# A change to a kernel

A Trainium2 kernel in raw Bass for eight cores. Each change is traced through the code before it is run; then its result is given, and at the end why.

## The inputs

From the reference program:

~~~python
kernel_name = 'mk_seq_preln_d1_jaxref_1024_004a15'
def setup_inputs(seed: int = 0):
    np.random.seed(seed)
    _w = jnp.asarray
    def _L0_attn_setup():
        import jax, jax.numpy as jnp
        import numpy as np
        key = jax.random.key(seed)
        ks = jax.random.split(key, 6)
        B, S, E, N, D = (2, 2048, 1024, 16, 64)
        x = jax.random.normal(ks[0], (B, S, E), dtype=jnp.float32)
        proj_weight = jax.random.normal(ks[1], (E, N, D), dtype=jnp.float32) / jnp.sqrt(float(E))
        attn_weight = jax.random.normal(ks[2], (N, D, D), dtype=jnp.float32) * 0.02
        value_weight = jax.random.normal(ks[3], (N, D, D), dtype=jnp.float32) * 0.02
        lim = 1.0 / np.sqrt(E)
        out_w = jax.random.uniform(ks[4], (E, E), dtype=jnp.float32, minval=-lim, maxval=lim)
        out_b = jax.random.uniform(ks[5], (E,), dtype=jnp.float32, minval=-lim, maxval=lim)
        return {'x': x, 'proj_weight': proj_weight, 'attn_weight': attn_weight, 'value_weight': value_weight, 'out_w': out_w, 'out_b': out_b}
    _L0_attn_in = _L0_attn_setup()
    def _L0_ffn_setup():
        import jax, jax.numpy as jnp
        import numpy as np
        HIDDEN = 1024
        INNER = 4096
        def _weight_quant(w):
            scale = 1.0 / jnp.clip(jnp.mean(jnp.abs(w)), 1e-05)
            wq = jnp.clip(jnp.round(w * scale), -1.0, 1.0) / scale
            return w + jax.lax.stop_gradient(wq - w)
        def _act_quant(x):
            scale = 127.0 / jnp.clip(jnp.max(jnp.abs(x), axis=-1, keepdims=True), 1e-05)
            xq = jnp.clip(jnp.round(x * scale), -128.0, 127.0) / scale
            return x + jax.lax.stop_gradient(xq - x)
        def _bitlinear(x, w):
            return jnp.einsum('bsi,oi->bso', _act_quant(x), _weight_quant(w))
        key = jax.random.key(seed)
        k0, k1, k2, k3 = jax.random.split(key, 4)
        x = jax.random.normal(k0, (4, 2048, HIDDEN), dtype=jnp.float32)
        w_gate = jax.random.normal(k1, (INNER, HIDDEN), dtype=jnp.float32) / np.sqrt(HIDDEN)
        w_up = jax.random.normal(k2, (INNER, HIDDEN), dtype=jnp.float32) / np.sqrt(HIDDEN)
        w_down = jax.random.normal(k3, (HIDDEN, INNER), dtype=jnp.float32) / np.sqrt(INNER)
        return {'x': x, 'w_gate': w_gate, 'w_up': w_up, 'w_down': w_down}
    _L0_ffn_in = _L0_ffn_setup()
    _d = {
        "L0_attn_x": _L0_attn_in["x"],
        "L0_attn_proj_weight": _L0_attn_in["proj_weight"],
        "L0_attn_attn_weight": _L0_attn_in["attn_weight"],
        "L0_attn_value_weight": _L0_attn_in["value_weight"],
        "L0_attn_out_w": _L0_attn_in["out_w"],
        "L0_attn_out_b": _L0_attn_in["out_b"],
        "L0_ffn_w_gate": _L0_ffn_in["w_gate"],
        "L0_ffn_w_up": _L0_ffn_in["w_up"],
        "L0_ffn_w_down": _L0_ffn_in["w_down"],
    }
    _x0 = _d["L0_attn_x"]
    _d["L0_attn_x"] = jax.random.normal(jax.random.fold_in(jax.random.key(seed), 1), (4, 4096, 1024), dtype=_x0.dtype)
    del _x0
    return _d
~~~

## The kernel

This version passes the check below. Parts that the changes do not touch are left out, as marked.

~~~python
import numpy as np
import concourse.bass as bass
import concourse.mybir as mybir
from concourse.bass_utils import run_bass_kernel_spmd
from contextlib import ExitStack
F32 = mybir.dt.float32
BF16 = mybir.dt.bfloat16
F8 = mybir.dt.float8e4
ALU = mybir.AluOpType
AFT = mybir.ActivationFunctionType
AX = mybir.AxisListType
M23 = 1.5 * 2.0**23
S, E = 4096, 1024
SEQ = 2048
INNER = 4096
NP = 8
NB = 8
NT = 32
NRC = 32
NBK = 32
NIT = NBK * NRC
NBT = NIT // 2
NTT = SEQ // 128
NIB = INNER // 512
NCH = 24
FIRST = ([("q", 0, k) for k in range(4)] +
         [("ws",), ("mht",), ("mhb",), ("mt", 0), ("mb", 0)])
JOB_AFTER = {}
for _p in range(1, NP):
    _jobs = [("q", _p, k) for k in range(4)] + [("mt", _p), ("mb", _p)]
    for _k, _j in enumerate(_jobs):
        JOB_AFTER[64 * (_p - 1) + 20 + 4 * _k] = _j
for _k in range(16):
    JOB_AFTER[64 * 7 + 6 + 3 * _k] = ("w", _k // 2, _k % 2)
JOB_NO = {j: i for i, j in enumerate(FIRST + [JOB_AFTER[t] for t in sorted(JOB_AFTER)])}
def stored_before(s):
    return sum(1 for u in range(s) if u % 8 >= 2 and u % 4 == s % 4)
def tile_after(s):
    if s < 0 or s % 2:
        return None
    r = 4 * (s // 8 + 1) + (s % 8) // 2
    return r if r < NT else None
TR_NO = {("x", 0): 0}
# ... lines 44 to 49 left out
def build_program():
    nc = bass.Bass("TRN2", target_bir_lowering=False)
    x_full = nc.dram_tensor("x_full", [S, E], F32, kind="ExternalInput").ap()
    pw_h = nc.dram_tensor("pw", [E, E], F32, kind="ExternalInput").ap()
    awp_h = nc.dram_tensor("awp", [8 * 128, 64], F32, kind="ExternalInput").ap()
    vwt_h = nc.dram_tensor("vwt", [8 * 128, 64], F32, kind="ExternalInput").ap()
    owT_h = nc.dram_tensor("owT", [E, E], F32, kind="ExternalInput").ap()
    ob_h = nc.dram_tensor("ob", [1, E], F32, kind="ExternalInput").ap()
    wgT_h = nc.dram_tensor("wgT", [E, INNER], F32, kind="ExternalInput").ap()
    wuT_h = nc.dram_tensor("wuT", [E, INNER], F32, kind="ExternalInput").ap()
    wdT_h = nc.dram_tensor("wdT", [INNER, E], F32, kind="ExternalInput").ap()
    id32_h = nc.dram_tensor("id32", [128, 128], F32, kind="ExternalInput").ap()
    idbf_h = nc.dram_tensor("idbf", [128, 128], BF16, kind="ExternalInput").ap()
    msk_h = nc.dram_tensor("msk", [8, 16], F32, kind="ExternalInput").ap()
    y_h = nc.dram_tensor("y", [SEQ, E], F32, kind="ExternalOutput").ap()
    h_d = nc.dram_tensor("h_d", [NP, 128, 2, S], BF16, kind="Internal").ap()
    at_d = nc.dram_tensor("at_d", [NTT, 128, NP, 2, 128], BF16, kind="Internal").ap()
    rc_d = nc.dram_tensor("rc_d", [NBK, 2, 512], F32, kind="Internal").ap()
    wgq_h = nc.dram_tensor("wgq", [128, NIB, 8, 512], F8, kind="Internal").ap()
    wuq_h = nc.dram_tensor("wuq", [128, NIB, 8, 512], F8, kind="Internal").ap()
    wdq_h = nc.dram_tensor("wdq", [128, 32, E], F8, kind="Internal").ap()
    def w_chunk(c):
        if c < 8:
            return wgT_h[c * 128:(c + 1) * 128, :]
        if c < 16:
            return wuT_h[(c - 8) * 128:(c - 7) * 128, :]
        if c < 24:
            return wdT_h[(c - 16) * 512:(c - 15) * 512, :].rearrange("(t q) n -> q t n", q=128)
        return owT_h[(c - 24) * 512:(c - 23) * 512, :].rearrange("(t q) n -> q t n", q=128)
    es = ExitStack()
    sem = lambda n: es.enter_context(nc.semaphore(n))
    def alloc(st, n, s, d):
        return st.enter_context(nc.sbuf_tensor(n, s, d))
    def psum(st, n, d=F32, w=512):
        return st.enter_context(nc.psum_tensor(n, [128, w], d))
    id32 = alloc(es, "id32s", [128, 128], F32)
    idb = alloc(es, "idb", [128, 128], BF16)
    ones32 = alloc(es, "ones32", [128, 128], F32)
# ... lines 88 to 90 left out
    asum = alloc(es, "asum", [128, 48], F32)
    asum3 = alloc(es, "asum3", [128, 3], F32)
    wbar = alloc(es, "wbar", [128, 3], F32)
    sw = alloc(es, "sw", [128, 3], F32)
    m23 = alloc(es, "m23", [128, 2], F32)
    mhp = alloc(es, "mhp", [128, NP, NB], F32)
    mh = alloc(es, "mh", [128, NP], F32)
    mhB = alloc(es, "mhB", [128, 16], F32)
    mx = alloc(es, "mx", [8, 2], F32)
    mrhs = alloc(es, "mrhs", [8, 16], F32)
    mq = alloc(es, "mq", [128, 4], F32)
# ... lines 102 to 109 left out
    raw = alloc(at, "raw", [128, 2, 4096], F32)
# ... lines 111 to 120 left out
        pw_hi = alloc(p1, "pw_hi", [128, 8, E], BF16)
        pw_lo = alloc(p1, "pw_lo", [128, 8, E], BF16)
# ... lines 123 to 140 left out
        ps = [psum(p2, f"ps{i}") for i in range(4)]
# ... lines 142 to 144 left out
        pm = psum(p2, "pm")
# ... lines 146 to 166 left out
    f_fo = alloc(ff, "f_fo", [128, 2], F32)
    f_gu = alloc(ff, "f_gu", [128, INNER], F32)
    f_wd = alloc(ff, "f_wd", [128, 32, E], F8)
    pf_g = [psum(ff, f"pf_g{i}") for i in range(2)]
    pf_u = [psum(ff, f"pf_u{i}") for i in range(2)]
    pf_t = [psum(ff, f"pf_t{i}", BF16, 1024) for i in range(2)]
    pf_d = [psum(ff, f"pf_d{i}") for i in range(2)]
    ff.close()
    def x_row(i):
        return (xr if i % 4 < 2 else xr2)[:, i % 2, :]
    d_c = sem("d_c"); v_c = sem("v_c"); d_bd = sem("d_bd"); g_bd0 = sem("g_bd0")
    g_bd = sem("g_bd")
    d_xa = [sem(f"d_xa{i}") for i in range(4)]
    d_pw = [sem(f"d_pw{i}") for i in range(8)]
    a_pw = sem("a_pw"); g_pw = sem("g_pw")
    v_var = sem("v_var"); a_std = sem("a_std"); v_ln = sem("v_ln"); a_hi = sem("a_hi")
    v_lo = sem("v_lo"); t_tr = sem("t_tr"); a_ht = sem("a_ht"); v_lt = sem("v_lt")
    t_h = sem("t_h"); a_hh = sem("a_hh"); v_hl = sem("v_hl")
    d_hs = [sem(f"d_hs{i}") for i in range(4)]
    d_raw = [sem("d_raw0"), sem("d_raw1")]; a_wa = sem("a_wa")
    v_as = sem("v_as"); v_mh = sem("v_mh"); t_ms = sem("t_ms"); v_ms = sem("v_ms")
    d_hb = [sem("d_hb0"), sem("d_hb1")]
    d_vt = [sem("d_vt0"), sem("d_vt1")]
    t_s = sem("t_s"); a_e = sem("a_e"); v_wl = sem("v_wl"); t_av = sem("t_av")
# ... lines 191 to 197 left out
    d_wg = [sem(f"d_wg{i}") for i in range(NIB)]
    d_wu = [sem(f"d_wu{i}") for i in range(NIB)]
    d_wd = [sem(f"d_wd{i}") for i in range(4)]
    f_var = sem("f_var"); f_std = sem("f_std"); f_xqd = sem("f_xqd")
    f_tr = sem("f_tr"); f_te = sem("f_te")
    f_g = sem("f_g"); f_si = sem("f_si"); f_u = sem("f_u"); f_gud = sem("f_gud")
    f_gqd = sem("f_gqd"); f_dn = sem("f_dn"); f_y = sem("f_y")
    d_y = [sem(f"d_y{i}") for i in range(4)]
    job_bank = {("q", 0, k): ps[k] for k in range(4)}
    pm_before, last = {}, None
    for j in JOB_NO:
        if j not in job_bank:
            pm_before[j] = last
            last = j
    def h_part(s, l):
        if s % 8 < 2:
            return hb[:, s % 8, l, (s // 8) * 512:(s // 8 + 1) * 512]
        return hst[:, s % 4, l, :]
    blk = es.enter_context(nc.Block())
    @blk.sync
    def _(sy):
        def load_x(r):
            if r >= 4:
                sy.wait_ge(v_ln, r - 3)
            sy.dma_start(out=xa[:, r % 4, :],
                         in_=x_full[r * 128:(r + 1) * 128, :]).then_inc(d_xa[r % 4], 16)
        sy.dma_start(out=idb[:], in_=idbf_h).then_inc(d_c, 16)
        for k in range(8):
            if k % 2 == 0:
                load_x(k // 2)
            sy.dma_start(out=raw[:, k // 4, (k % 4) * E:(k % 4 + 1) * E],
                         in_=pw_h[k * 128:(k + 1) * 128, :]).then_inc(d_pw[k], 16)
        sy.dma_start(out=id32[:], in_=id32_h).then_inc(d_c, 16)
        sy.dma_start(out=msk[:], in_=msk_h).then_inc(d_c, 16)
        sy.wait_ge(g_bd0, 1)
        for k, src in ((0, awp_h), (1, vwt_h)):
            sv = src.rearrange("(p t d) e -> t d p e", p=NP, t=2)
            for t in range(2):
                sy.dma_start(out=bdf[64 * t:64 * t + 64, k, :, 64 * t:64 * t + 64],
                             in_=sv[t]).then_inc(d_bd, 16)
        for s in range(-1, 64):
            if tile_after(s + 1) is not None:
                r = tile_after(s + 1)
                if r == 4:
                    load_x(4)
                    load_x(5)
                if r + 2 < NT:
                    load_x(r + 2)
            if s >= 8 and s % 2 == 0 and (s - 8) // 2 < NCH:
                c = (s - 8) // 2
                if c < 2:
                    sy.wait_ge(a_pw, 8)
                    sy.wait_ge(g_pw, 8)
                else:
                    sy.wait_ge(a_wa, 2 * c - 2)
                sy.dma_start(out=raw[:, c % 2, :], in_=w_chunk(c)).then_inc(d_raw[c % 2], 16)
        def load_hb(p):
            sy.dma_start(out=hb[:, p % 2], in_=h_d[p]).then_inc(d_hb[p % 2], 16)
        def turn_h(p):
            for l in range(2):
                src = hb[:, p, l, :] if p < 2 else h_d[p, :, l, :]
                sy.dma_start_transpose(out=vv[p % 2][:, l], in_=src).then_inc(d_vt[p % 2], 16)
        def load_raw(c):
            if c < 2:
                sy.wait_ge(a_wa, 48)
            elif c < NCH + 2:
                sy.wait_ge(a_tq, c - 1)
            sy.dma_start(out=raw[:, c % 2, :], in_=w_chunk(c)).then_inc(d_raw[c % 2], 16)
        sy.wait_ge(v_hl, 58)
        sy.wait_ge(v_ln, NT)
        turn_h(0)
# ... lines 269 to 334 left out
            sy.wait_ge(f_op, 2 * (i - 1))
            sy.dma_start(out=atl[:, i % 2], in_=at_d[i]).then_inc(d_atl[i % 2], 16)
    @blk.gpsimd
    def _(gp):
        gp.memset(bdf[:], 0.0)
        gp.drain().then_inc(g_bd0, 1)
        for k in range(8):
            src = raw[:, k // 4, (k % 4) * E:(k % 4 + 1) * E]
            gp.wait_ge(a_pw, k + 1)
            gp.tensor_tensor(pw_lo[:, k, :], src, pw_hi[:, k, :],
                             ALU.subtract).then_inc(g_pw, 1)
        gp.wait_ge(d_bd, 64)
        for k in range(2):
            gp.tensor_copy(bd[:, 2 * k], bdf[:, k])
        gp.drain()
        for k in range(2):
            gp.tensor_tensor(bd[:, 2 * k + 1], bdf[:, k], bd[:, 2 * k], ALU.subtract)
        gp.drain().then_inc(g_bd, 1)
        for s in range(64):
            b, p = s // 8, s % 8
            if p < 2:
                continue
            gp.wait_ge(v_hl, s + 1)
            gp.dma_start(out=h_d[p, :, :, b * 512:(b + 1) * 512],
                         in_=hst[:, s % 4]).then_inc(d_hs[s % 4], 16)
        def store_ternary(c):
            m, k = c // 8, c % 2
            gp.wait_ge(a_tq, c + 1)
            if c < 16:
                dst = (wgq_h, wuq_h)[m][:, :, c % 8, :]
                gp.dma_start(out=dst, in_=qb[:, k, :].rearrange("q (b n) -> q b n", n=512)
                             ).then_inc(o_wq[k], 16)
            else:
                t0 = 4 * (c - 16)
                gp.dma_start(out=wdq_h[:, t0:t0 + 4, :],
                             in_=qb[:, k, :].rearrange("q (b n) -> q b n", n=E)
                             ).then_inc(o_wq[k], 16)
        def split_ow(c):
            k, t0 = c % 2, 4 * (c - NCH)
            gp.wait_ge(d_raw[k], 16 * (NCH // 2 + c // 2 + 1))
            buf = raw[:, k, :].rearrange("q (t n) -> q t n", n=E)
            for t in range(4):
                for e in (0, 512):
                    gp.tensor_copy(ow_hi[:, t0 + t, e:e + 512], buf[:, t, e:e + 512])
                    gp.drain()
                    gp.tensor_tensor(ow_lo[:, t0 + t, e:e + 512], buf[:, t, e:e + 512],
                                     ow_hi[:, t0 + t, e:e + 512], ALU.subtract)
            gp.drain().then_inc(g_ow, 1)
        def x_bias(i):
            gp.wait_ge(d_x[i % 4], 16 * (i // 4 + 1))
            gp.tensor_tensor(x_row(i), x_row(i), obb[:], ALU.add).then_inc(g_xb, 1)
# ... lines 386 to 417 left out
    def _(te):
        def transpose_tile(r):
            k = r % 2
            te.wait_ge(v_lo, r + 1)
            if r >= 2:
                te.wait_ge(a_ht, r - 1)
                te.wait_ge(v_lt, r - 1)
            for c in range(8):
                te.transpose(pth[k][:, c * 128:(c + 1) * 128],
                             lhi[:, k, c * 128:(c + 1) * 128], idb[:])
            for c in range(8):
                mm = te.transpose(ptl[k][:, c * 128:(c + 1) * 128],
                                  llo[:, k, c * 128:(c + 1) * 128], idb[:])
            mm.then_inc(t_tr, 1)
        def job(kind, p=0, k=0):
            j = (kind, p, k)[:{"q": 3, "w": 3, "mt": 2, "mb": 2}.get(kind, 1)]
            if j not in job_bank:
                if pm_before[j] is not None:
                    te.wait_ge(v_ms, JOB_NO[pm_before[j]] + 1)
            elif kind == "q":
                te.wait_ge(a_ht, NT)
                te.wait_ge(v_lt, NT)
            out = job_bank.get(j, pm)
            h = hb[:, p % 2]
            if kind == "q":
                if p == 0:
                    te.wait_ge(g_bd, 1)
                    te.wait_ge(v_hl, 57)
                elif k == 0 and p >= 2:
                    te.wait_ge(d_hb[p % 2], 16 * (p // 2))
                for i, (al, hl) in enumerate(((0, 0), (0, 1), (1, 0))):
                    mm = te.matmul(out[:], bd[:, al, p, :], h[:, hl, k * 512:(k + 1) * 512],
                                   start=(i == 0), stop=(i == 2))
            elif kind == "w":
                te.wait_ge(g_ow, 2)
                for i, (vl, o) in enumerate(((2, ow_hi), (2, ow_lo), (3, ow_hi))):
                    mm = te.matmul(out[:], bd[:, vl, p, :], o[:, p, k * 512:(k + 1) * 512],
                                   start=(i == 0), stop=(i == 2))
            elif kind == "mt":
                te.wait_ge(v_ms, JOB_NO["q", p, 3] + 1)
                mm = te.transpose(pm[0:4, 0:128], mq[:], id32[:])
            elif kind == "mb":
                mm = te.matmul(pm[:, 0:8], ones32[0:4, :], mrhs[0:4, 0:8],
                               start=True, stop=True)
            elif kind == "ws":
                te.wait_ge(v_as, 1)
                mm = te.matmul(pm[:, 0:3], ones32[:], asum3[:], start=True, stop=True)
            elif kind == "mht":
                te.wait_ge(v_mh, 1)
                mm = te.transpose(pm[0:8, 0:128], mh[:], id32[:])
            else:
                mm = te.matmul(pm[:, 0:16], ones32[0:8, :], mrhs[:], start=True, stop=True)
            mm.then_inc(t_ms, 1)
        te.wait_ge(d_c, 48)
        for r in range(4):
            transpose_tile(r)
        for s in range(64):
            b, p = s // 8, s % 8
            if p == 0:
                te.wait_ge(a_ht, 4 * b + 4)
                te.wait_ge(v_lt, 4 * b + 4)
            if s >= 4:
                te.wait_ge(v_hl, s - 3)
            for j, (w, l) in enumerate(((pw_hi, lnT_hi), (pw_hi, lnT_lo), (pw_lo, lnT_hi))):
                for c in range(8):
                    if s == 0 and j == 0:
                        te.wait_ge(g_pw, c + 1)
                    mm = te.matmul(ph[s % 4][:], w[:, c, p * 128:(p + 1) * 128],
                                   l[:, b % 2, c, :], start=(j == 0 and c == 0),
                                   stop=(j == 2 and c == 7))
            mm.then_inc(t_h, 1)
            if tile_after(s) is not None:
                transpose_tile(tile_after(s))
            if 57 <= s < 61:
                job("q", 0, s - 57)
        te.wait_ge(v_hl, 64)
        for j in FIRST[4:]:
            job(*j)
        def scores(it):
            p, sc, rc = it // 128, (it // 32) % 4, it % 32
            if it % 128 == 0:
                te.wait_ge(v_ms, JOB_NO["q", p, 3] + 1)
            if it >= 2:
                te.wait_ge(a_e, 2 * (it - 1))
            h, q = hb[:, p % 2], qq[p % 2]
            for j, (hl, ql) in enumerate(((0, 0), (0, 1), (1, 0))):
                for hx in range(2):
                    mm = te.matmul(ps[2 * (it % 2) + hx][:],
                                   h[64 * hx:64 * hx + 64, hl, rc * 128:(rc + 1) * 128],
                                   q[64 * hx:64 * hx + 64, ql, sc * 512:(sc + 1) * 512],
                                   start=(j == 0), stop=(j == 2), tile_position=(64 * hx, 0))
                    if j == 2:
                        mm.then_inc(t_s, 1)
        w16 = w32.bitcast(BF16)
        def value(it, w, vl, first=False, last=False):
            n, rc, v = it // 32, it % 32, vv[(it // 128) % 2]
            for g in range(4):
                te.matmul(av[n % 2][32 * g:32 * g + 32, :], v[:, vl, rc, 32 * g:32 * g + 32],
                          w[g // 2], start=(first and rc == 0), stop=(last and rc == 31),
                          tile_position=(0, 32 * g))
        def batch(t):
# ... lines 519 to 535 left out
            for i, it in enumerate(its):
                for g, w in enumerate((whi[i][0], wl[i][0], whi[i][1], wl[i][1])):
                    mm = te.matmul(psm[32 * g:32 * g + 32, :], onesb[:], w,
                                   start=(it % 32 == 0), stop=(it % 32 == 31),
                                   tile_position=(0, 32 * g))
            mm.then_inc(t_av, 1)
        scores(0)
        scores(1)
        for t in range(NBT):
            if t + 1 < NBT:
                scores(2 * t + 2)
                scores(2 * t + 3)
            batch(t)
            if t in JOB_AFTER:
                job(*JOB_AFTER[t])
        def out_proj(i):
            te.wait_ge(d_atl[i % 2], 16 * (i // 2 + 1))
            for eh in range(2):
                if i == 0:
                    te.wait_ge(v_at, NBK - 1)
                    te.wait_ge(v_ms, len(JOB_NO))
                    te.wait_ge(g_ow, 2)
                else:
# ... lines 559 to 561 left out
                for j, (al, o) in enumerate(((0, ow_hi), (0, ow_lo), (1, ow_hi))):
                    for p in range(NP):
                        mm = te.matmul(pf_d[eh][:], atl[:, i % 2, p, al, :],
                                       o[:, p, eh * 512:(eh + 1) * 512],
                                       start=(j == 0 and p == 0), stop=(j == 2 and p == 7))
                mm.then_inc(f_op, 1)
        def x_transpose(i):
            k = TR_NO["x", i]
            te.wait_ge(f_xqd, i + 1)
            if k >= 2:
                te.wait_ge(f_te, k - 1)
            else:
                te.wait_ge(v_sm, NBK)
                te.wait_ge(v_at, NBK)
            for c in range(8):
                mm = te.transpose(pf_t[k % 2][:, c * 128:(c + 1) * 128],
                                  f_xq[:, c * 128:(c + 1) * 128], idb[:])
            mm.then_inc(f_tr, 1)
        out_proj(0)
        for i in range(NTT + 1):
# ... lines 582 to 585 left out
            if i < NTT:
                te.wait_ge(f_te, TR_NO["x", i] + 1)
                for ib in range(NIB):
# ... lines 589 to 593 left out
                    for c in range(8):
                        mm = te.matmul(pf_g[n % 2][:], f_xT[:, i % 2, c * 128:(c + 1) * 128],
                                       f_wg[:, ib, c], start=(c == 0), stop=(c == 7))
                    mm.then_inc(f_g, 1)
                    if i == 0:
                        te.wait_ge(d_wu[ib], 16)
                    if n >= 2:
                        te.wait_ge(f_gud, n - 1)
                    for c in range(8):
                        mm = te.matmul(pf_u[n % 2][:], f_xT[:, i % 2, c * 128:(c + 1) * 128],
                                       f_wu[:, ib, c], start=(c == 0), stop=(c == 7))
                    mm.then_inc(f_u, 1)
            if i + 1 < NTT:
                x_transpose(i + 1)
            if i >= 1:
                j = i - 1
                for c in range(4):
# ... lines 611 to 613 left out
                    for ic in range(8):
                        o = c * 1024 + ic * 128
                        mm = te.transpose(pf_t[k % 2][:, ic * 128:(ic + 1) * 128],
                                          f_gq[:, o:o + 128], idb[:])
                    mm.then_inc(f_tr, 1)
                for eh in range(2):
                    te.wait_ge(f_x1, 2 * min(j + 2, NTT - 1) + eh + 1)
                    if j:
                        te.wait_ge(f_y, 2 * (j - 1) + eh + 1)
                    for ic in range(32):
                        if eh == 0 and ic % 8 == 0:
                            te.wait_ge(f_te, TR_NO["g", j, ic // 8] + 1)
                            if j == 0:
                                te.wait_ge(d_wd[ic // 8], 16)
                        mm = te.matmul(pf_d[eh][:], f_gT[:, ic * 128:(ic + 1) * 128],
                                       f_wd[:, ic, eh * 512:(eh + 1) * 512],
                                       start=(ic == 0), stop=(ic == 31))
                    mm.then_inc(f_dn, 1)
    @blk.scalar
    def _(ac):
        def split_pw(k):
            ac.wait_ge(d_pw[k], 16)
            ac.copy(pw_hi[:, k, :], raw[:, k // 4, (k % 4) * E:(k % 4 + 1) * E]
                    ).then_inc(a_pw, 1)
        def std_hi(r):
            k = r % 2
            ac.wait_ge(v_var, r + 1)
            ac.activation(sd[:, k:k + 1], mv[:, k, 1:2], AFT.Sqrt, bias=eps_t[:, 0:1],
                          scale=1.0).then_inc(a_std, 1)
            ac.wait_ge(v_ln, r + 1)
            if r >= 2:
                ac.wait_ge(t_tr, r - 1)
            ac.copy(lhi[:, k, :], lnt[:, k, :]).then_inc(a_hi, 1)
        def tile_hi(r):
            b, t = r // 4, r % 4
            ac.wait_ge(t_tr, r + 1)
            ac.copy(lnT_hi[:, b % 2, :, t * 128:(t + 1) * 128],
                    pth[r % 2][:].rearrange("q (c n) -> q c n", n=128)).then_inc(a_ht, 1)
        ac.wait_ge(v_c, 1)
        for r in range(4):
            split_pw(2 * r)
            split_pw(2 * r + 1)
            std_hi(r)
            if r:
                tile_hi(r - 1)
        tile_hi(3)
        for s in range(-1, 64):
            if tile_after(s + 1) is not None:
                std_hi(tile_after(s + 1))
            if s < 0:
                continue
            ac.wait_ge(t_h, s + 1)
            if s % 8 >= 2 and stored_before(s):
                ac.wait_ge(d_hs[s % 4], 16 * stored_before(s))
            ac.copy(h_part(s, 0), ph[s % 4][:]).then_inc(a_hh, 1)
            if tile_after(s) is not None:
                tile_hi(tile_after(s))
            if 12 <= s < 60:
                u = s - 12
                c, o = u // 2, (u % 2) * 2048
                ac.wait_ge(d_raw[c % 2], 16 * (c // 2 + 1))
                buf = raw[:, c % 2, o:o + 2048]
                ac.activation(buf, buf, AFT.Abs, accum_out=asum[:, u:u + 1]).then_inc(a_wa, 1)
        for it in range(NIT):
            p, sc = it // 128, (it // 32) % 4
            for hx in range(2):
                if it % 128 == 0 and hx == 0:
                    ac.wait_ge(v_ms, JOB_NO["mb", p] + 1)
                ac.wait_ge(t_s, 2 * it + hx + 1)
                if it >= 4:
# ... lines 684 to 705 left out
        def std(i):
            ac.wait_ge(f_var, i + 1)
            ac.activation(f_c[:, 0:1], f_mv[:, 1:2], AFT.Sqrt, bias=eps_t[:, 0:1],
                          scale=1.0).then_inc(f_std, 1)
        def x_evac(i):
            k = TR_NO["x", i]
            ac.wait_ge(f_tr, k + 1)
            if i >= 2:
                ac.wait_ge(f_u, (i - 1) * NIB)
            ac.copy(f_xT[:, i % 2, :], pf_t[k % 2][:]).then_inc(f_te, 1)
        std(0)
        x_evac(0)
        for i in range(NTT + 1):
# ... lines 719 to 730 left out
            if i >= 1:
                j = i - 1
                for c in range(4):
                    k = TR_NO["g", j, c]
                    ac.wait_ge(f_tr, k + 1)
                    if j:
                        ac.wait_ge(f_dn, 2 * j)
                    ac.copy(f_gT[:, c * 1024:(c + 1) * 1024], pf_t[k % 2][:]).then_inc(f_te, 1)
    @blk.vector
    def _(v):
        v.memset(eps_t[:], 1e-5)
        v.memset(m23[:, 0:1], M23)
        v.memset(m23[:, 1:2], -M23)
        v.memset(onesb[:], 1.0)
        v.memset(ones32[:], 1.0)
        v.drain().then_inc(v_c, 1)
        def norm(r):
            k = r % 2
            v.wait_ge(d_xa[r % 4], 16 * (r // 4 + 1))
            v.bn_stats(bn[:, k, 0:6], xa[:, r % 4, 0:512])
            v.bn_stats(bn[:, k, 6:12], xa[:, r % 4, 512:1024])
            v.drain()
            v.bn_aggr(mv[:, k, :], bn[:, k, :])
            v.drain().then_inc(v_var, 1)
            v.wait_ge(a_std, r + 1)
            v.reciprocal(rs[:, k:k + 1], sd[:, k:k + 1])
            v.drain()
            if r >= 2:
                v.wait_ge(a_hi, r - 1)
            v.tensor_scalar(lnt[:, k, :], xa[:, r % 4, :], mv[:, k, 0:1], rs[:, k:k + 1],
                            ALU.subtract, ALU.mult)
            v.drain().then_inc(v_ln, 1)
        def norm_lo(r):
            k = r % 2
            v.wait_ge(a_hi, r + 1)
            if r >= 2:
                v.wait_ge(t_tr, r - 1)
            v.tensor_tensor(llo[:, k, :], lnt[:, k, :], lhi[:, k, :],
                            ALU.subtract).then_inc(v_lo, 1)
        def tile_lo(r):
            b, t = r // 4, r % 4
            v.wait_ge(t_tr, r + 1)
            v.tensor_copy(lnT_lo[:, b % 2, :, t * 128:(t + 1) * 128],
                          ptl[r % 2][:].rearrange("q (c n) -> q c n", n=128)).then_inc(v_lt, 1)
        def maxima(np_):
            v.reduce_max(mx[0:np_, :], pm[0:np_, 0:128].rearrange("q (t d) -> q t d", t=2),
                         axis=AX.X)
            v.drain()
            mr = mrhs[0:np_, 0:2 * np_].rearrange("q (j t) -> q t j", t=2)
            mk = msk[0:np_, 0:2 * np_].rearrange("q (j t) -> q t j", t=2)
            for t in range(2):
                v.tensor_scalar(mr[:, t, :], mk[:, t, :], mx[0:np_, t:t + 1], None, ALU.mult)
        def job(kind, p=0, k=0):
            j = (kind, p, k)[:{"q": 3, "w": 3, "mt": 2, "mb": 2}.get(kind, 1)]
            v.wait_ge(t_ms, JOB_NO[j] + 1)
            bank = job_bank.get(j, pm)
            if kind == "w":
                hi = ow_hi[:, p, k * 512:(k + 1) * 512]
                v.tensor_copy(hi, bank[:])
                v.drain()
                v.tensor_tensor(ow_lo[:, p, k * 512:(k + 1) * 512], bank[:], hi, ALU.subtract)
            elif kind == "q":
                hi = qq[p % 2][:, 0, k * 512:(k + 1) * 512]
                v.tensor_copy(hi, bank[:])
                v.reduce_max(mq[:, k:k + 1], bank[:], axis=AX.X, apply_absolute_value=True)
                v.drain()
                v.tensor_tensor(qq[p % 2][:, 1, k * 512:(k + 1) * 512], bank[:], hi,
                                ALU.subtract)
            elif kind == "mt":
                maxima(4)
            elif kind == "mb":
                src = pm[:, 0:8].rearrange("q (j t) -> q t j", t=2)
                to = cb[:, p % 2, :].rearrange("q (j t) -> q t j", t=2)
                for t in range(2):
                    v.tensor_scalar(to[:, t, :], src[:, t, :],
                                    mhB[:, 2 * p + t:2 * p + t + 1], None, ALU.mult)
            elif kind == "ws":
                v.tensor_scalar(wbar[:], pm[:, 0:3], 1.0 / (E * INNER), 1e-5,
                                ALU.mult, ALU.max)
                v.drain()
                v.reciprocal(sw[:], wbar[:])
            elif kind == "mht":
                maxima(8)
            else:
                v.tensor_scalar(mhB[:], pm[:, 0:16], -1.01, None, ALU.mult)
            v.drain().then_inc(v_ms, 1)
        for r in range(4):
            norm(r)
            norm_lo(r)
            if r:
                tile_lo(r - 1)
        tile_lo(3)
        for s in range(-1, 64):
            r = tile_after(s + 1)
            if r is not None:
                norm(r)
            if s >= 0:
                b, p = s // 8, s % 8
                v.wait_ge(a_hh, s + 1)
                v.reduce_max(mhp[:, p, b:b + 1], h_part(s, 0), axis=AX.X,
                             apply_absolute_value=True)
                v.tensor_tensor(h_part(s, 1), ph[s % 4][:], h_part(s, 0),
                                ALU.subtract).then_inc(v_hl, 1)
            if r is not None:
                norm_lo(r)
            if tile_after(s) is not None:
                tile_lo(tile_after(s))
            if 58 <= s < 62:
                job("q", 0, s - 58)
        v.wait_ge(a_wa, 48)
        v.reduce_sum(asum3[:], asum[:].rearrange("q (m c) -> q m c", m=3), axis=AX.X)
        v.drain().then_inc(v_as, 1)
        v.reduce_max(mh[:], mhp[:], axis=AX.X)
        v.drain().then_inc(v_mh, 1)
        for j in FIRST[4:]:
            job(*j)
        w16 = w32.bitcast(BF16)
        def low(it):
            k = it % 4
            v.wait_ge(a_e, 2 * it + 2)
            if it >= 4:
                v.wait_ge(t_av, it // 2 - 1)
            v.tensor_tensor(wlo[:, k, :], w32[:, k, :], w16[:, k, 1::2],
                            ALU.subtract).then_inc(v_wl, 1)
        def sums_out(n):
            v.wait_ge(t_av, 16 * n + 16)
            v.tensor_copy(sums[:], psm[:]).then_inc(v_sm, 1)
        def recips(n):
            v.wait_ge(d_t, 64 * (n + 1))
            tv = t16[:].rearrange("q (h l c) -> q h l c", h=2, l=2)
            rv = rcp[:].rearrange("q (h c) -> q h c", h=2)
            v.tensor_tensor(rv, tv[:, :, 0, :], tv[:, :, 1, :], ALU.add)
            v.drain()
            v.reciprocal(rcp[:], rcp[:])
            v.drain().then_inc(v_rc, 1)
        def normed(n):
            v.wait_ge(d_rb, 32 * (n + 1))
            if n:
                v.wait_ge(g_ah, n)
            v.tensor_tensor(at32[:], av[n % 2][:], rbc[:],
                            ALU.mult).then_inc(v_at, 1)
        for t in range(NBT):
            n, bt = t // 16, t % 16
            low(2 * t)
            low(2 * t + 1)
            if n and bt == 0:
                sums_out(n - 1)
            if n and bt == 3:
                recips(n - 1)
            if n and bt == 7:
                normed(n - 1)
            if t - 1 in JOB_AFTER:
                job(*JOB_AFTER[t - 1])
        def x_one(i):
            v.wait_ge(g_xb, i + 1)
            for eh in range(2):
                v.wait_ge(f_op, 2 * i + eh + 1)
                xd = x_row(i)[:, eh * 512:(eh + 1) * 512]
                v.tensor_tensor(xd, xd, pf_d[eh][:], ALU.add).then_inc(f_x1, 1)
            v.drain()
        def stats(i):
            if i:
                v.wait_ge(f_std, i)
            xt = x_row(i)
            v.bn_stats(f_bn[:, 0:6], xt[:, 0:512])
            v.bn_stats(f_bn[:, 6:12], xt[:, 512:1024])
            v.drain()
            v.bn_aggr(f_mv[:], f_bn[:])
            v.drain().then_inc(f_var, 1)
            v.tensor_scalar(f_d[:], xt, f_mv[:, 0:1], None, ALU.subtract)
            v.drain()
            v.reduce_max(f_c[:, 1:2], f_d[:], axis=AX.X, apply_absolute_value=True)
        def quant_rows(i):
# ... lines 904 to 919 left out
            if i:
                v.wait_ge(f_tr, TR_NO["x", i - 1] + 1)
            v.tensor_scalar(f_xq[:], f_d[:], -M23, None, ALU.add).then_inc(f_xqd, 1)
        def result(j):
            for eh in range(2):
                v.wait_ge(f_dn, 2 * j + eh + 1)
                xd = x_row(j)[:, eh * 512:(eh + 1) * 512]
                v.scalar_tensor_tensor(xd, pf_d[eh][:], f_fo[:, j % 2:j % 2 + 1], xd,
                                       ALU.mult, ALU.add).then_inc(f_y, 1)
        sums_out(NBK - 1)
        recips(NBK - 1)
# ... lines 931 to 934 left out
        for i in range(NTT):
# ... lines 936 to 939 left out
            for ib in range(NIB):
# ... lines 941 to 944 left out
                v.tensor_tensor(gu, f_sg[:, n % 2, :], pf_u[n % 2][:],
                                ALU.mult).then_inc(f_gud, 1)
                v.drain()
                v.reduce_max(f_mx[:, ib:ib + 1], gu, axis=AX.X, apply_absolute_value=True)
# ... lines 949 to 995 left out
    id32 = np.eye(128, dtype=np.float32)
# ... lines 997 to 1012 left out
~~~

## The check

Each version is built for the chip and then run in the instruction-level simulator with its race detector on. The run must end, and the outputs must be finite and agree with the reference within bounds. A version can fail by a data race, a semaphore race, a deadlock, NaN or inf, wrong values, a read of memory that it has not written, or a refusal by the build. The simulator fills memory that was never written with NaN and refuses most reads of bytes that still belong to an earlier tile.

## Change 1, to the kernel above

~~~diff
--- before.py
+++ after.py
@@ -24,8 +24,8 @@
 NIB = INNER // 512
 NCH = 24
 FIRST = ([("q", 0, k) for k in range(4)] +
-         [("ws",), ("mht",), ("mhb",), ("mt", 0), ("mb", 0)])
-JOB_AFTER = {}
+         [("mht", 0), ("mhb", 0), ("mt", 0), ("ws",), ("mb", 0)])
+JOB_AFTER = {1: ("mht", 1), 3: ("mhb", 1)}
 for _p in range(1, NP):
     _jobs = [("q", _p, k) for k in range(4)] + [("mt", _p), ("mb", _p)]
     for _k, _j in enumerate(_jobs):
@@ -174,10 +174,10 @@
     ff.close()
     def x_row(i):
         return (xr if i % 4 < 2 else xr2)[:, i % 2, :]
-    d_c = sem("d_c"); v_c = sem("v_c"); d_bd = sem("d_bd"); g_bd0 = sem("g_bd0")
+    d_id = sem("d_id"); d_c = sem("d_c"); v_c = sem("v_c"); d_bd = sem("d_bd"); g_bd0 = sem("g_bd0")
     g_bd = sem("g_bd")
     d_xa = [sem(f"d_xa{i}") for i in range(4)]
-    d_pw = [sem(f"d_pw{i}") for i in range(8)]
+    d_pw = [sem(f"d_pw{i}") for i in range(16)]
     a_pw = sem("a_pw"); g_pw = sem("g_pw")
     v_var = sem("v_var"); a_std = sem("a_std"); v_ln = sem("v_ln"); a_hi = sem("a_hi")
     v_lo = sem("v_lo"); t_tr = sem("t_tr"); a_ht = sem("a_ht"); v_lt = sem("v_lt")
@@ -204,6 +204,8 @@
     f_gqd = sem("f_gqd"); f_dn = sem("f_dn"); f_y = sem("f_y")
     d_y = [sem(f"d_y{i}") for i in range(4)]
     job_bank = {("q", 0, k): ps[k] for k in range(4)}
+    job_bank.update({("mht", 0): ps[0], ("mhb", 0): ps[1], ("mt", 0): ps[2], ("ws",): ps[0],
+                     ("mb", 0): ps[3]})
     pm_before, last = {}, None
     for j in JOB_NO:
         if j not in job_bank:
@@ -221,12 +223,13 @@
                 sy.wait_ge(v_ln, r - 3)
             sy.dma_start(out=xa[:, r % 4, :],
                          in_=x_full[r * 128:(r + 1) * 128, :]).then_inc(d_xa[r % 4], 16)
-        sy.dma_start(out=idb[:], in_=idbf_h).then_inc(d_c, 16)
-        for k in range(8):
-            if k % 2 == 0:
-                load_x(k // 2)
-            sy.dma_start(out=raw[:, k // 4, (k % 4) * E:(k % 4 + 1) * E],
-                         in_=pw_h[k * 128:(k + 1) * 128, :]).then_inc(d_pw[k], 16)
+        sy.dma_start(out=idb[:], in_=idbf_h).then_inc(d_id, 16)
+        for r in range(4):
+            load_x(r)
+        for o in (0, 512):
+            for k in range(8):
+                sy.dma_start(out=raw[:, k // 4, (k % 4) * E + o:(k % 4) * E + o + 512],
+                             in_=pw_h[k * 128:(k + 1) * 128, o:o + 512]).then_inc(d_pw[k + o // 64], 16)
         sy.dma_start(out=id32[:], in_=id32_h).then_inc(d_c, 16)
         sy.dma_start(out=msk[:], in_=msk_h).then_inc(d_c, 16)
         sy.wait_ge(g_bd0, 1)
@@ -246,8 +249,8 @@
             if s >= 8 and s % 2 == 0 and (s - 8) // 2 < NCH:
                 c = (s - 8) // 2
                 if c < 2:
-                    sy.wait_ge(a_pw, 8)
-                    sy.wait_ge(g_pw, 8)
+                    sy.wait_ge(a_pw, 16)
+                    sy.wait_ge(g_pw, 16)
                 else:
                     sy.wait_ge(a_wa, 2 * c - 2)
                 sy.dma_start(out=raw[:, c % 2, :], in_=w_chunk(c)).then_inc(d_raw[c % 2], 16)
@@ -338,11 +341,12 @@
     def _(gp):
         gp.memset(bdf[:], 0.0)
         gp.drain().then_inc(g_bd0, 1)
-        for k in range(8):
-            src = raw[:, k // 4, (k % 4) * E:(k % 4 + 1) * E]
-            gp.wait_ge(a_pw, k + 1)
-            gp.tensor_tensor(pw_lo[:, k, :], src, pw_hi[:, k, :],
-                             ALU.subtract).then_inc(g_pw, 1)
+        for u in range(16):
+            k, o = u % 8, (u // 8) * 512
+            gp.wait_ge(a_pw, u + 1)
+            gp.tensor_tensor(pw_lo[:, k, o:o + 512],
+                             raw[:, k // 4, (k % 4) * E + o:(k % 4) * E + o + 512],
+                             pw_hi[:, k, o:o + 512], ALU.subtract).then_inc(g_pw, 1)
         gp.wait_ge(d_bd, 64)
         for k in range(2):
             gp.tensor_copy(bd[:, 2 * k], bdf[:, k])
@@ -430,19 +434,21 @@
                                   llo[:, k, c * 128:(c + 1) * 128], idb[:])
             mm.then_inc(t_tr, 1)
         def job(kind, p=0, k=0):
-            j = (kind, p, k)[:{"q": 3, "w": 3, "mt": 2, "mb": 2}.get(kind, 1)]
+            j = (kind, p, k)[:{"ws": 1, "q": 3, "w": 3}.get(kind, 2)]
             if j not in job_bank:
                 if pm_before[j] is not None:
                     te.wait_ge(v_ms, JOB_NO[pm_before[j]] + 1)
             elif kind == "q":
                 te.wait_ge(a_ht, NT)
                 te.wait_ge(v_lt, NT)
+            elif kind != "ws":
+                te.wait_ge(v_ms, JOB_NO[j])
             out = job_bank.get(j, pm)
             h = hb[:, p % 2]
             if kind == "q":
                 if p == 0:
                     te.wait_ge(g_bd, 1)
-                    te.wait_ge(v_hl, 57)
+                    te.wait_ge(v_hl, 25)
                 elif k == 0 and p >= 2:
                     te.wait_ge(d_hb[p % 2], 16 * (p // 2))
                 for i, (al, hl) in enumerate(((0, 0), (0, 1), (1, 0))):
@@ -455,20 +461,20 @@
                                    start=(i == 0), stop=(i == 2))
             elif kind == "mt":
                 te.wait_ge(v_ms, JOB_NO["q", p, 3] + 1)
-                mm = te.transpose(pm[0:4, 0:128], mq[:], id32[:])
+                mm = te.transpose(out[0:4, 0:128], mq[:], id32[:])
             elif kind == "mb":
-                mm = te.matmul(pm[:, 0:8], ones32[0:4, :], mrhs[0:4, 0:8],
+                mm = te.matmul(out[:, 0:8], ones32[0:4, :], mrhs[0:4, 0:8],
                                start=True, stop=True)
             elif kind == "ws":
                 te.wait_ge(v_as, 1)
-                mm = te.matmul(pm[:, 0:3], ones32[:], asum3[:], start=True, stop=True)
+                mm = te.matmul(out[:, 0:3], ones32[:], asum3[:], start=True, stop=True)
             elif kind == "mht":
-                te.wait_ge(v_mh, 1)
-                mm = te.transpose(pm[0:8, 0:128], mh[:], id32[:])
+                te.wait_ge(v_mh, p + 1)
+                mm = te.transpose(out[0:8, 0:128], mh[:], id32[:])
             else:
-                mm = te.matmul(pm[:, 0:16], ones32[0:8, :], mrhs[:], start=True, stop=True)
+                mm = te.matmul(out[:, 0:16], ones32[0:8, :], mrhs[:], start=True, stop=True)
             mm.then_inc(t_ms, 1)
-        te.wait_ge(d_c, 48)
+        te.wait_ge(d_id, 16)
         for r in range(4):
             transpose_tile(r)
         for s in range(64):
@@ -481,22 +487,33 @@
             for j, (w, l) in enumerate(((pw_hi, lnT_hi), (pw_hi, lnT_lo), (pw_lo, lnT_hi))):
                 for c in range(8):
                     if s == 0 and j == 0:
+                        te.wait_ge(a_pw, c + 1)
+                    if s == 0 and j == 2:
                         te.wait_ge(g_pw, c + 1)
+                    if s == 4 and j == 0 and c == 0:
+                        te.wait_ge(g_pw, 16)
                     mm = te.matmul(ph[s % 4][:], w[:, c, p * 128:(p + 1) * 128],
                                    l[:, b % 2, c, :], start=(j == 0 and c == 0),
                                    stop=(j == 2 and c == 7))
             mm.then_inc(t_h, 1)
             if tile_after(s) is not None:
                 transpose_tile(tile_after(s))
-            if 57 <= s < 61:
-                job("q", 0, s - 57)
-        te.wait_ge(v_hl, 64)
-        for j in FIRST[4:]:
-            job(*j)
+            if 55 <= s < 59:
+                job("q", 0, s - 55)
+            elif s == 59:
+                te.wait_ge(d_c, 32)
+                job("mht", 0)
+            elif s == 60:
+                job("mhb", 0)
+            elif s == 61:
+                job("mt", 0)
+                job("ws")
+            elif s == 62:
+                job("mb", 0)
         def scores(it):
             p, sc, rc = it // 128, (it // 32) % 4, it % 32
             if it % 128 == 0:
-                te.wait_ge(v_ms, JOB_NO["q", p, 3] + 1)
+                te.wait_ge(v_ms, JOB_NO["q", p, 3] + 1 if p else JOB_NO["mb", 0] + 1)
             if it >= 2:
                 te.wait_ge(a_e, 2 * (it - 1))
             h, q = hb[:, p % 2], qq[p % 2]
@@ -541,6 +558,7 @@
             mm.then_inc(t_av, 1)
         scores(0)
         scores(1)
+        te.wait_ge(v_hl, 64)
         for t in range(NBT):
             if t + 1 < NBT:
                 scores(2 * t + 2)
@@ -631,10 +649,11 @@
                     mm.then_inc(f_dn, 1)
     @blk.scalar
     def _(ac):
-        def split_pw(k):
-            ac.wait_ge(d_pw[k], 16)
-            ac.copy(pw_hi[:, k, :], raw[:, k // 4, (k % 4) * E:(k % 4 + 1) * E]
-                    ).then_inc(a_pw, 1)
+        def split_pw(u):
+            k, o = u % 8, (u // 8) * 512
+            ac.wait_ge(d_pw[u], 16)
+            ac.copy(pw_hi[:, k, o:o + 512],
+                    raw[:, k // 4, (k % 4) * E + o:(k % 4) * E + o + 512]).then_inc(a_pw, 1)
         def std_hi(r):
             k = r % 2
             ac.wait_ge(v_var, r + 1)
@@ -651,9 +670,10 @@
                     pth[r % 2][:].rearrange("q (c n) -> q c n", n=128)).then_inc(a_ht, 1)
         ac.wait_ge(v_c, 1)
         for r in range(4):
-            split_pw(2 * r)
-            split_pw(2 * r + 1)
             std_hi(r)
+            if r >= 2:
+                for u in range(4 * r - 8, 4 * r - 4):
+                    split_pw(u)
             if r:
                 tile_hi(r - 1)
         tile_hi(3)
@@ -668,6 +688,9 @@
             ac.copy(h_part(s, 0), ph[s % 4][:]).then_inc(a_hh, 1)
             if tile_after(s) is not None:
                 tile_hi(tile_after(s))
+            if s < 2:
+                for u in range(4 * s + 8, 4 * s + 12):
+                    split_pw(u)
             if 12 <= s < 60:
                 u = s - 12
                 c, o = u // 2, (u % 2) * 2048
@@ -743,8 +766,9 @@
         v.memset(m23[:, 1:2], -M23)
         v.memset(onesb[:], 1.0)
         v.memset(ones32[:], 1.0)
+        v.memset(mhp[:], 0.0)
         v.drain().then_inc(v_c, 1)
-        def norm(r):
+        def moments(r):
             k = r % 2
             v.wait_ge(d_xa[r % 4], 16 * (r // 4 + 1))
             v.bn_stats(bn[:, k, 0:6], xa[:, r % 4, 0:512])
@@ -752,6 +776,8 @@
             v.drain()
             v.bn_aggr(mv[:, k, :], bn[:, k, :])
             v.drain().then_inc(v_var, 1)
+        def norm(r):
+            k = r % 2
             v.wait_ge(a_std, r + 1)
             v.reciprocal(rs[:, k:k + 1], sd[:, k:k + 1])
             v.drain()
@@ -760,6 +786,10 @@
             v.tensor_scalar(lnt[:, k, :], xa[:, r % 4, :], mv[:, k, 0:1], rs[:, k:k + 1],
                             ALU.subtract, ALU.mult)
             v.drain().then_inc(v_ln, 1)
+        def max_h():
+            v.drain()
+            v.reduce_max(mh[:], mhp[:], axis=AX.X)
+            v.drain().then_inc(v_mh, 1)
         def norm_lo(r):
             k = r % 2
             v.wait_ge(a_hi, r + 1)
@@ -772,8 +802,8 @@
             v.wait_ge(t_tr, r + 1)
             v.tensor_copy(lnT_lo[:, b % 2, :, t * 128:(t + 1) * 128],
                           ptl[r % 2][:].rearrange("q (c n) -> q c n", n=128)).then_inc(v_lt, 1)
-        def maxima(np_):
-            v.reduce_max(mx[0:np_, :], pm[0:np_, 0:128].rearrange("q (t d) -> q t d", t=2),
+        def maxima(np_, bank):
+            v.reduce_max(mx[0:np_, :], bank[0:np_, 0:128].rearrange("q (t d) -> q t d", t=2),
                          axis=AX.X)
             v.drain()
             mr = mrhs[0:np_, 0:2 * np_].rearrange("q (j t) -> q t j", t=2)
@@ -781,7 +811,7 @@
             for t in range(2):
                 v.tensor_scalar(mr[:, t, :], mk[:, t, :], mx[0:np_, t:t + 1], None, ALU.mult)
         def job(kind, p=0, k=0):
-            j = (kind, p, k)[:{"q": 3, "w": 3, "mt": 2, "mb": 2}.get(kind, 1)]
+            j = (kind, p, k)[:{"ws": 1, "q": 3, "w": 3}.get(kind, 2)]
             v.wait_ge(t_ms, JOB_NO[j] + 1)
             bank = job_bank.get(j, pm)
             if kind == "w":
@@ -797,33 +827,51 @@
                 v.tensor_tensor(qq[p % 2][:, 1, k * 512:(k + 1) * 512], bank[:], hi,
                                 ALU.subtract)
             elif kind == "mt":
-                maxima(4)
+                maxima(4, bank)
             elif kind == "mb":
-                src = pm[:, 0:8].rearrange("q (j t) -> q t j", t=2)
+                src = bank[:, 0:8].rearrange("q (j t) -> q t j", t=2)
                 to = cb[:, p % 2, :].rearrange("q (j t) -> q t j", t=2)
                 for t in range(2):
                     v.tensor_scalar(to[:, t, :], src[:, t, :],
                                     mhB[:, 2 * p + t:2 * p + t + 1], None, ALU.mult)
             elif kind == "ws":
-                v.tensor_scalar(wbar[:], pm[:, 0:3], 1.0 / (E * INNER), 1e-5,
+                v.tensor_scalar(wbar[:], bank[:, 0:3], 1.0 / (E * INNER), 1e-5,
                                 ALU.mult, ALU.max)
                 v.drain()
                 v.reciprocal(sw[:], wbar[:])
             elif kind == "mht":
-                maxima(8)
+                maxima(8, bank)
             else:
-                v.tensor_scalar(mhB[:], pm[:, 0:16], -1.01, None, ALU.mult)
+                v.tensor_scalar(mhB[:], bank[:, 0:16], -1.01, None, ALU.mult)
             v.drain().then_inc(v_ms, 1)
+        moments(0)
+        norm(0)
         for r in range(4):
-            norm(r)
+            if r < 3:
+                moments(r + 1)
             norm_lo(r)
+            if r < 3:
+                norm(r + 1)
             if r:
                 tile_lo(r - 1)
         tile_lo(3)
         for s in range(-1, 64):
             r = tile_after(s + 1)
             if r is not None:
+                moments(r)
                 norm(r)
+            if s == 60:
+                job("mht", 0)
+            elif s == 61:
+                v.wait_ge(a_wa, 48)
+                v.reduce_sum(asum3[:], asum[:].rearrange("q (m c) -> q m c", m=3), axis=AX.X)
+                v.drain().then_inc(v_as, 1)
+                job("mhb", 0)
+            elif s == 62:
+                job("mt", 0)
+                job("ws")
+            elif s == 63:
+                job("mb", 0)
             if s >= 0:
                 b, p = s // 8, s % 8
                 v.wait_ge(a_hh, s + 1)
@@ -835,15 +883,10 @@
                 norm_lo(r)
             if tile_after(s) is not None:
                 tile_lo(tile_after(s))
-            if 58 <= s < 62:
-                job("q", 0, s - 58)
-        v.wait_ge(a_wa, 48)
-        v.reduce_sum(asum3[:], asum[:].rearrange("q (m c) -> q m c", m=3), axis=AX.X)
-        v.drain().then_inc(v_as, 1)
-        v.reduce_max(mh[:], mhp[:], axis=AX.X)
-        v.drain().then_inc(v_mh, 1)
-        for j in FIRST[4:]:
-            job(*j)
+            if 56 <= s < 60:
+                job("q", 0, s - 56)
+            if s == 59:
+                max_h()
         w16 = w32.bitcast(BF16)
         def low(it):
             k = it % 4
@@ -873,6 +916,8 @@
             n, bt = t // 16, t % 16
             low(2 * t)
             low(2 * t + 1)
+            if t == 0:
+                max_h()
             if n and bt == 0:
                 sums_out(n - 1)
             if n and bt == 3:
~~~

### Trace

**Step 1. Hunks in order.**
- `FIRST`/`JOB_AFTER`: `mht`, `mhb`, `mt`, `ws`, `mb` reordered; new jobs `("mht",1)`, `("mhb",1)` after batches 1 and 3.
- Semaphores: `d_id` added, `d_pw` grows to 16.
- `job_bank`: first-head jobs go to `ps[0..3]` rather than `pm`.
- Sync: four x tiles first, then `pw` in 16 half-width loads; waits of 16 before `raw` is reused.
- GpSimd: `pw_lo` in 16 halves.
- Tensor: `job` waits and banks; start wait `d_id`; `a_pw`/`g_pw` waits at s=0 and s=4; jobs inside the s loop; `scores` waits for `mb`; `v_hl` 64 moved after `scores(1)`.
- Scalar: `split_pw` in halves, the last eight in s=0,1.
- Vector: `mhp` zeroed, `moments` split from `norm`, `max_h` twice, jobs moved into the s loop.

**Step 2. Job numbers.** q0..q3 are 0..3, then mht0=4, mhb0=5, mt0=6, ws=7, mb0=8, mht1=9, mhb1=10, and q(1,0)=11 at key 20. Vector runs q at s=56..59, mht0 at 60, mhb0 at 61, mt0 and ws at 62, mb0 at 63, mht1 at t=2, mhb1 at t=4. Its `v_ms` counts match this numbering, and `t_ms` follows the same order on Tensor. The tuple slice gives `("mht",0)` and `("ws",)`, which are the dictionary keys.

**Step 3. pw halves.** Load index `k + o // 64` gives 0..7 for o=0 and 8..15 for o=512, matching `u` in `split_pw`. At s=0, j=0 reads `pw_hi[:, c, 0:128]`, unit u=c, after `a_pw >= c+1`; j=2 reads `pw_lo` after `g_pw >= c+1`. Columns 512 and above start at p=4, thus s=4, behind `te.wait_ge(g_pw, 16)`; GpSimd's last subtract itself waited for `a_pw` 16, so `pw_hi` is covered too. Is `raw` overwritten early? Chunks 0 and 1 wait for 16 on both counters.

Could this deadlock? Units 0..7 are split at r=2 and r=3, before Scalar needs `t_h`. Units 8..15 come after the s=0 and s=1 copies, which need only the first half. Tensor at s=4 then finds 16 reachable.

**Step 4. Prologue of Vector.** Order: m0, n0, m1, lo0, n1, m2, lo1, n2, tile_lo0, m3, lo2, n3, tile_lo1, lo3, tile_lo2, tile_lo3. `moments(2)` overwrites `mv[:,0]`; its old readers are Scalar's Sqrt, covered by `a_std` 1 in `norm(0)`, and `norm(0)`, followed by a drain. `norm(2)` overwrites `lnt[:,0]` after `a_hi` 1 and after lo0, with drains between. `sd[:,0]` is rewritten only after `v_var` 3, after the reciprocal of tile 0.

Cycle check: `norm(2)` needs `a_std` 3, Scalar first does `tile_hi(0)` needing `t_tr` 1, which needs `v_lo` 1, earlier on Vector. `norm(3)` needs `a_std` 4, behind `tile_hi(1)` and `t_tr` 2, which needs `v_lo` 2, also earlier. No circle.

**Step 5. q jobs moved to s=55..58.** `tile_after(54)` is 31, so all 32 transposes are issued before s=55 and the `a_ht`/`v_lt` NT waits are reachable. q for head 0 reads `hb[:,0]` columns up to 2047, blocks b=0..3; the last is s=24, so `v_hl >= 25` is exact. Vector reads at s=56..59, after Tensor's increment.

**Step 6. Tail of the s loop.**
- Te s=59: mht0 needs `v_ms` 4 and `v_mh` 1. Vector gives both at the end of s=59, needing `t_h` 60, issued before the job.
- Te s=60: mhb0 needs `v_ms` 5, from mht0 at the head of Vector's s=60.
- Te s=61: mt0 needs 6. Vector s=61 waits `a_wa` 48, supplied by Scalar's u=47 at s=59, then sets `v_as`, then mhb0 with `t_ms` 6. `ws` has its `v_as`.
- Te s=62: mb0 needs 8, from mt0 and ws at Vector s=62.
- Vector s=63: mb0 with `t_ms` 9, already issued.

Each wait points to something earlier. The d_c wait of 32 counts `id32` and `msk`; Vector's `msk` read follows through `t_ms` 5. `idb` is covered by `d_id`.

**Step 7. Banks.** mht0 overwrites ps[0] after `v_ms` 4, when all q banks were read. `ws` overwrites ps[0] without its own `v_ms` wait: is mht0's read finished? The preceding Tensor job mt0 waited `v_ms` 6, past mht0's 5. mb0 in ps[3] is read before `v_ms` 9, and `scores` waits for 9.

Batches may write banks that overlay `ph`; `te.wait_ge(v_hl, 64)` stands before the first batch, and Vector's wait on `a_hh` covers Scalar's reads. mht1 into `pm` has no `pm_before`, yet comes after that wait. mhb1 waits `v_ms` 10, and q(1,0) waits 11.

**Step 8. Values and shared small buffers.** At the first `max_h`, s=59 is complete: head 0's last block is s=56, so its maximum is full. Heads 4..7 lack block 7, whose column holds the memset 0.0, so no NaN. Only `mhB[:,0:2]` is used by mb0. The second `max_h` at t=0 follows s=63 and opens with a drain; it rewrites `mh` after Tensor's mht0 read (`t_ms` 5). mht1 waits `v_mh` 2.

`mrhs`: mt0 rewrites after `t_ms` 6, when mhb0 has read it; mht1 rewrites after `t_ms` 9, when mb0 has. mhb1 replaces `mhB` at t=4, before mb1. Head 0's `cb` was already made and its maximum is unchanged.

**Step 9. Scores before `v_hl` 64.** `scores(0)` reads `hb[:,0]`, finished at s=56. `v_ms` 9 is raised by a drain after Vector's s=62 work, so those bytes have landed. Scalar's exponent writes follow `v_ms` 9 and its own s=63 copy; `t_s` also follows the s=63 matmuls, since the Trainium skill's TensorE page says MATMULs complete in program order. `sw` is ready for Scalar, because 9 exceeds ws's 8.

**Step 10. Batch loop.** Tensor t=1 runs mht1 after Vector t=0's `max_h`; Vector takes it at t=2. Tensor t=3 needs `v_ms` 10 from the end of Vector t=2, whose `low(5)` needs only batches through t=0. No cycle.

**Step 11. Left out.** The overlays of `w32`, `qq`, `cb` and the middle of `batch` are not printed, nor are other possible `d_c` waits; nothing is assumed about them.

**Step 12. Forecast.** Every changed hand-off closes. The riskiest access is `ws` writing ps[0], closed by mt0's `te.wait_ge(v_ms, JOB_NO[j])`; next comes the partial `mhp`, closed by `v.memset(mhp[:], 0.0)` and the second `max_h`. A pass is the forecast, with some doubt left for unseen overlays.

Verdict before the run: it passes the check (chance of passing: 85 in 100).

### Result

The version passed the check. It also gave the right result on a Trainium2 chip.

## Why change 1 passed

A near version failed with a data race:

~~~text
RaceCondition: Single-core race (core 0)
READ(mhp) without proper synchronization with prior op WRITE(mhp) which is DVE instruction #382, but this READ is only synchronized with DVE instructions through #381.
Prior Instruction I-42983 : DVE TensorReduce out=[dt.float32@mhp_set+63:[[64, 128], [1, 1]]] in=[dt.bfloat16@hst_set+3072:[[4096, 128], [1, 512]]] op=AluOpType.max axis=AxisListType.X apply_absolute_value=True 
Current Instruction I-42989 : DVE TensorReduce out=[dt.float32@mh_set:[[8, 128], [1, 8]]] in=[dt.float32@mhp_set:[[64, 128], [8, 8], [1, 8]]] op=AluOpType.max axis=AxisListType.X 
~~~

From that version to this one:

~~~diff
--- before.py
+++ after.py
@@ -788,4 +788,5 @@
             v.drain().then_inc(v_ln, 1)
         def max_h():
+            v.drain()
             v.reduce_max(mh[:], mhp[:], axis=AX.X)
             v.drain().then_inc(v_mh, 1)
~~~

The tight place is the second `max_h()`, called at t=0 after `low(0)` and `low(1)`. It reads all of `mhp`, whose last column is written at s=63. Vector's last drain before that write ends `job("mb", 0)`, which runs ahead of the column's `reduce_max` in the same iteration. After that write come the `h_part` subtract and the two `low` subtracts, none with a drain. The waits on `a_e` say nothing about this `reduce_max`.

The near version lacks only `v.drain()` at the head of `max_h`. Its message names this pair: the write at `mhp_set+63` is p=7, b=7, from `hst_set+3072`, slot 3. It is DVE #382, while the read of `mhp` is synchronized only through #381. The added drain closes that gap.

The first `max_h`, at s=59, follows `job("q", 0, 3)`, which ends in a drain. In the kernel before the change, `v.drain().then_inc(v_as, 1)` stood between the last `mhp` write and its reduction.

The rule is the message's, and the Trainium skill's VectorE page agrees that a same-engine read-after-write needs synchronization beyond program order. That page also says one intervening Vector operation removed the stale reads it measured. The near version on a chip is not run.

The trace in hindsight. The forecast was right. Step 8 decided it: the second `max_h` "follows s=63 and opens with a drain". It did not show that no other drain lies between the s=63 `reduce_max` and that call, and step 12 credits the memset and the second call rather than the drain. The pass settles the step 12 doubt about overlays for this run. Step 11 names the left-out lines, and nothing rests on them.

To carry over. When a reduction moves away from a drain that happened to precede it, find the last write to its input on the same Vector queue and check that a drain, or a wait that proves that write complete, stands between them at every call, since one call may be covered by a neighbour and another not.
